# Soft-capped attention followed by a top-one mixture of experts, with norms

A Trainium2 kernel in raw Bass, and a series of changes to it. Each change is traced through the code, then its result is given.

The kernel runs attention over 64 groups, each a pair of heads in one of eight batches of 512 tokens, with scores, P·V and projections on the Tensor engine, tanh and exp on the Scalar engine, normalisation on the Vector engine and pair sums on GpSimd. The bodies run a few groups ahead, and in up to six of every eight groups a step of a batch's residual, layer norm, routing or next-batch preparation is fitted in, sharing the PSUM bank `DEN` and the SBUF buffers `xh`, `ss` and `rs`. GpSimd scatters the routed rows to DRAM, and 46 slot tiles of 128 rows then pass through load, transpose, up projection, SiLU, transpose, down projection and store, with buffers rotating by three. The gathered expert rows are scaled by the routing score, added to `x` and normalised. Counting semaphores order the engines, and `Steps.after` makes an engine wait for its own instruction before it goes on.

## The inputs

The reference program's inputs, by name, type and shape:

~~~text
L0_attn_tokens: float32 [8, 512, 128]
L0_attn_norm_w: float32 [128]
L0_attn_Wq: float32 [128, 1024]
L0_attn_Wkv: float32 [128, 2048]
L0_attn_Wo: float32 [1024, 128]
L0_attn_q_gamma: float32 [16, 64]
L0_attn_k_gamma: float32 [16, 64]
L0_ffn_rms_w: float32 [128]
L0_ffn_gate_w: float32 [8, 128]
L0_ffn_W1: float32 [8, 128, 512]
L0_ffn_b1: float32 [8, 512]
L0_ffn_W2: float32 [8, 512, 128]
L0_ffn_b2: float32 [8, 128]
~~~

## The kernel

This version passes the check below. Parts that the changes do not touch are left out, as marked.

~~~python
from contextlib import ExitStack
import concourse.bass as bass
import concourse.mybir as mybir
F32 = mybir.dt.float32
F32R = mybir.dt.float32r
I32 = mybir.dt.int32
ALU = mybir.AluOpType
ACT = mybir.ActivationFunctionType
AX_X = mybir.AxisListType.X
P = 128
D = 128
HEADS, DH = 16, 64
BATCHES, SEQ = 8, 512
TOKENS = BATCHES * SEQ
PAIRS = HEADS // 2
GROUPS = BATCHES * PAIRS
QT = SEQ // P
TILES = TOKENS // P
EXPERTS, FF = 8, 512
FK = FF // P
PART_TOKEN_TILES = (TILES - QT, QT)
PART_SLOT_TILES = tuple(t + EXPERTS - 1 for t in PART_TOKEN_TILES)
A_TILES, SLOT_TILES = PART_SLOT_TILES[0], sum(PART_SLOT_TILES)
PART_DRAM_TILES = tuple(EXPERTS * t + EXPERTS - 1 for t in PART_TOKEN_TILES)
DRAM_TILES = sum(PART_DRAM_TILES)
LEAD_TILES = 15
ROUND_TILES = 9
LOOP_ROUNDS = (A_TILES - LEAD_TILES) // ROUND_TILES
REST_TILES = range(LEAD_TILES + LOOP_ROUNDS * ROUND_TILES, SLOT_TILES)
ZERO_TILES = 32
ZEROS_STORED = 16 * -(-DRAM_TILES // ZERO_TILES)
CLAMP = 50.0
EPS_ATTN = 1.1920928955078125e-07
EPS_FFN = 1e-6
EPS_LN = 1e-5
TINY = 1e-24
NORM_CHUNKS = [range(0, 4 * QT), range(4 * QT, 7 * QT), range(7 * QT, 8 * QT)]
RSQRT_MAGIC = float(0x5F3759DF)
class Steps:
    def __init__(self, engine, sem):
        self.engine, self.sem, self.n = engine, sem, 0
    def restart(self):
        self.engine.sem_clear(self.sem)
        self.n = 0
    def after(self, instruction):
        instruction.then_inc(self.sem, 1)
        self.n += 1
        self.engine.wait_ge(self.sem, self.n)
def build(nc, tokens, norm_w, wq, wkv, wo, q_gamma, k_gamma, rms_w, gate_w, w1, b1, w2, b2, out):
    sorted_x = nc.dram_tensor("sorted_x", [DRAM_TILES * P, D], F32, kind="Internal").ap()
    sorted_ys = [nc.dram_tensor(f"sorted_y{part}", [n * P, D], F32, kind="Internal").ap()
                 for part, n in enumerate(PART_SLOT_TILES)]
    with ExitStack() as ctx:
        def sb(name, shape, dt=F32):
            return ctx.enter_context(nc.sbuf_tensor(name, shape, dt))
        def sem(name):
            return ctx.enter_context(nc.semaphore(name))
# ... lines 58 to 129 left out
        ra, rb = sq_flat[:, 0:TILES * EXPERTS], sq_flat[:, TILES * EXPERTS:2 * TILES * EXPERTS]
        cmp_n, cmp_s = sq_flat[:, 0:A_TILES * EXPERTS], sq_flat[:, 2 * TILES * EXPERTS:(2 * TILES + A_TILES) * EXPERTS]
        w_f = pr[:, 1, :, :].rearrange("p a b -> p (a b)")[:, 0:PAIRS * 3 * P].rearrange("p (c n) -> p c n", c=PAIRS)
        p0 = pr[:, 0, :, :].rearrange("p a b -> p (a b)")
        p1 = pr[:, 1, :, :].rearrange("p a b -> p (a b)")
        pre = [p0[:, m * FF:(m + 1) * FF] for m in range(3)]
        hid = [p0[:, (3 + m) * FF:(4 + m) * FF] for m in range(3)]
        xs = [p0[:, 6 * FF + m * P:6 * FF + (m + 1) * P] for m in range(3)]
        xst = [p0[:, 6 * FF + (3 + m) * P:6 * FF + (4 + m) * P] for m in range(3)]
        th = [p1[:, m * FF:(m + 1) * FF] for m in range(3)]
        ht_sb = p1[:, 3 * FF:4 * FF]
        ys = [p1[:, 4 * FF + m * P:4 * FF + (m + 1) * P] for m in range(3)]
        yr = at[:].rearrange("p c n -> p (c n)").rearrange("p (t d) -> p t d", d=D)
        ps = ctx.enter_context(nc.psum_tensor("ps", [P, 8, 512], F32))
        S = [ps[:, 2 * k:2 * k + 2, :] for k in range(2)]
        AV, DEN, XA, XB = ps[:, 4, :], ps[:, 5, :], ps[:, 6, :], ps[:, 7, :]
        U = [ps[:, m, :] for m in range(3)]
        HT, Y, XST = ps[:, 3, :], ps[:, 4, 0:D], ps[:, 6, 0:P]
        x0_loaded, x_loaded = sem("x0_loaded"), sem("x_loaded")
# ... lines 149 to 168 left out
        hot_ready, ranked, ranks_copied = sem("hot_ready"), sem("ranked"), sem("ranks_copied")
        slots_ready = sem("slots_ready")
        next_slot_ready, xq_free = sem("next_slot_ready"), sem("xq_free")
        scattered = sem("scattered")
        rows_known, owners_ready = sem("rows_known"), sem("owners_ready")
        shifted_ready, score_exp_done = sem("shifted_ready"), sem("score_exp_done")
        xs_loaded = [sem(f"xs_loaded{m}") for m in range(3)]
        y_stored = [sem(f"y_stored{m}") for m in range(3)]
        xs_transposed, xst_ready, up_done = sem("xs_transposed"), sem("xst_ready"), sem("up_done")
        pre_ready, th_ready, hid_ready = sem("pre_ready"), sem("th_ready"), sem("hid_ready")
        h_transposed, ht_copied, down_done, y_ready = sem("h_transposed"), sem("ht_copied"), sem("down_done"), sem("y_ready")
        gathered = [sem(f"gathered{n}") for n in range(TILES // QT)]
        norm_ready = sem("norm_ready")
        out_ready, out_stored = sem("out_ready"), sem("out_stored")
        block = ctx.enter_context(nc.Block())
        LEAD = 4
        ROUNDS = BATCHES - 1
        def total(i, k, each, plus):
            n = each * k + plus
            return n if i is None else i * (each * PAIRS) + n
        def batch(i, k, plus=0):
            n = k // PAIRS + plus
            return n if i is None else i + n
        def experts(engine, s, n):
            _, values = nc.values_load_multi_w_load_instructions(
                owner[0:1, bass.ds(s, n)], engines=[engine], min_val=0, max_val=EXPERTS - 1)
            return values
        @block.sync
        def _(sp):
# ... lines 198 to 219 left out
            sp.wait_ge(zeros_stored, ZEROS_STORED)
            sp.dma_start(b_1[:].rearrange("p e f -> p (e f)"), b1.to_broadcast([P, EXPERTS * FF])).then_inc(ffn_loaded, 16)
            sp.dma_start(b_2[:].rearrange("p e f -> p (e f)"), b2.to_broadcast([P, EXPERTS * D])).then_inc(ffn_loaded, 16)
            def load(s, m):
# ... lines 224 to 226 left out
            sp.wait_ge(scattered, 16 * PART_TOKEN_TILES[0])
            sp.wait_ge(pv_done, GROUPS - 1)
            sp.wait_ge(sums_ready, GROUPS - 1)
            for m in range(3):
                load(m, m)
# ... lines 232 to 250 left out
        def _(pool):
            steps = Steps(pool, pool_steps)
            nc.gpsimd.memset(ident[:], 0.0).then_inc(made, 1)
            nc.gpsimd.memset(ones[:], 1.0).then_inc(made, 1)
            nc.gpsimd.iota(count_i[:], pattern=[[1, 64]], base=0, channel_multiplier=0).then_inc(made, 1)
            pool.wait_ge(made, 3)
            nc.gpsimd.affine_select(out=ident[:], in_=ident[:], compare_op=ALU.not_equal, fill=1.0, base=0,
                                    pattern=[[-1, P]], channel_multiplier=1).then_inc(consts_ready, 1)
            nc.gpsimd.affine_select(out=before[:], in_=ones[:], compare_op=ALU.is_gt, fill=0.0, base=0,
                                    pattern=[[1, P]], channel_multiplier=-1).then_inc(consts_ready, 1)
            nc.gpsimd.memset(zeros, 0.0).then_inc(zeroed, 1)
            def body(i, k, first=False):
                pair = pr[:, k % 2, :, :]
                pool.wait_ge(exp_done, total(i, k, 2, 1))
                steps.after(nc.gpsimd.tensor_tensor(pair_sums[:, 0, :], pair[:, 0, :], pair[:, 1, :], ALU.add))
                pool.wait_ge(exp_done, total(i, k, 2, 2))
                steps.after(nc.gpsimd.tensor_tensor(pair_sums[:, 1, :], pair[:, 2, :], pair[:, 3, :], ALU.add))
                if not first:
                    pool.wait_ge(den_done, total(i, k, 1, 0))
                nc.gpsimd.tensor_tensor(sums[:], pair_sums[:, 0, :], pair_sums[:, 1, :], ALU.add).then_inc(sums_ready, 1)
                if k % PAIRS == 3 and k > PAIRS:
                    scatter(batch(i, k))
                pool.wait_ge(sums_ready, total(i, k, 1, 1))
            def scatter(n):
                pool.wait_ge(slots_ready, n)
                nc.gpsimd.tensor_tensor(next_slot[:], next_slot[:], incl[:, :, QT - 1], ALU.add).then_inc(next_slot_ready, 1)
                pool.wait_ge(zeros_stored, ZEROS_STORED)
                for t in range(QT):
                    nc.gpsimd.indirect_dma_start(
                        out=sorted_x, out_offset=bass.IndirectOffsetOnAxis(ap=batch_slot[:, t:t + 1], axis=0),
                        in_=xq[:, t, :], in_offset=None).then_inc(scattered, 16)
                pool.wait_ge(scattered, n * (16 * QT))
                pool.sem_inc(xq_free, 1)
            pool.wait_ge(w_split, 2)
            nc.gpsimd.tensor_tensor(w_lo[:, 1:PAIRS, :], w_f[:, 1:PAIRS, :], w_hi[:, 1:PAIRS, :].bitcast(F32),
                                    ALU.subtract).then_inc(w_split, 1)
            for k in range(LEAD):
                body(None, k, first=k == 0)
            with pool.Fori(0, ROUNDS) as i:
                steps.restart()
                for k in range(LEAD, LEAD + PAIRS):
                    body(i, k)
            steps.restart()
            for k in range(GROUPS - LEAD, GROUPS):
                body(None, k)
            scatter(BATCHES)
            first = 0
            for part in range(2):
                stored = A_TILES if part == 0 else SLOT_TILES
                for m in range(3):
                    pool.wait_ge(y_stored[m], 16 * len(range(m, stored, 3)))
                pool.wait_ge(rows_known, part + 1)
                for t in range(first, first + PART_TOKEN_TILES[part]):
                    nc.gpsimd.indirect_dma_start(
                        out=yr[:, t, :], out_offset=None, in_=sorted_ys[part],
                        in_offset=bass.IndirectOffsetOnAxis(ap=row[:, t:t + 1], axis=0)).then_inc(gathered[t // QT], 16)
                first += PART_TOKEN_TILES[part]
        @block.scalar
        def _(act):
            def squares(i, k, first=False):
                act.wait_ge(qk_projected, total(i, k, 1, 1))
                if not first:
# ... lines 313 to 315 left out
            def copy_v(g, half, copies):
                act.wait_ge(v_projected, copies)
                nc.scalar.activation(v[:, g % 4:g % 4 + 2, 2 * half:2 * half + 2, :].rearrange("p g t d -> p t g d"),
                                     DEN.rearrange("p (t g d) -> p t g d", t=2, g=2), ACT.Copy).then_inc(v_copied, 1)
            def tanh(i, k, j):
                act.wait_ge(scored, total(i, k, 4, j + 1))
                nc.scalar.activation(pr[:, k % 2, j, :], S[j % 2].rearrange("p a b -> p (a b)"), ACT.Tanh,
                                     scale=1.0 / CLAMP).then_inc(tanh_done, 1)
            def exps(i, k, half):
                act.wait_ge(tanh_done, total(i, k, 4, 2 * half + 2))
                w = pr[:, k % 2, 2 * half:2 * half + 2, :].rearrange("p a b -> p (a b)")
                nc.scalar.activation(w, w, ACT.Exp, scale=CLAMP / DH ** 0.5).then_inc(exp_done, 1)
            def high(dst, src, scale, done):
                nc.scalar.activation(dst, src, ACT.Copy, scale=scale).then_inc(done, 1)
            def high_q(i, k):
                act.wait_ge(q_transposed, total(i, k, 1, 1))
                high(qt_hi[:, k % 2, :], XB, scale_qk[:, 0, k % PAIRS:k % PAIRS + 1], qt_hi_ready)
            def high_k(i, k):
                act.wait_ge(k_transposed, total(i, k, 1, 1))
                high(kt_hi[:, k % 2, :], XA, scale_qk[:, 1, k % PAIRS:k % PAIRS + 1], kt_hi_ready)
            def high_xt(n):
                act.wait_ge(xt_transposed, n)
                high(xt_hi[:], DEN, norm_col[:, 0:1], xt_hi_ready)
            def router_steps(c, n):
                if c == 1:
                    act.wait_ge(xq_transposed, n)
                    high(xrt[:], DEN, rms_col[:, 0:1], xrt_ready)
                if c == 2:
                    act.wait_ge(logits_done, n)
                    high(batch_logits[:].rearrange("p a b -> p (a b)"), DEN[:, 0:QT * EXPERTS], 1.0, logits_copied)
                if c == 3:
                    act.wait_ge(ranked, n)
                    high(ranks[:].rearrange("p a e t -> p (a e t)"), DEN[:, 0:2 * QT * EXPERTS], 1.0, ranks_copied)
            def body(i, k, first=False, prepare=True, score_next=True):
                c, done = k % PAIRS, k >= PAIRS
                if score_next:
                    if not first:
                        act.wait_ge(pv_done, total(i, k, 1, 0))
                        act.wait_ge(sums_ready, total(i, k, 1, 0))
                    tanh(i, k + 1, 0)
                if prepare:
                    squares(i, k + 2)
                if score_next:
                    tanh(i, k + 1, 1)
                if done and c in (2, 3):
                    router_steps(c, batch(i, k))
                if score_next:
                    exps(i, k + 1, 0)
                    tanh(i, k + 1, 2)
                if prepare:
                    copy_v(k + 2 - k % 2, k % 2, total(i, k, 1, 3))
                    high_q(i, k + 2)
                    high_k(i, k + 2)
                if score_next:
                    tanh(i, k + 1, 3)
                if done and c == 1:
                    router_steps(c, batch(i, k))
                if c == 5 and k < GROUPS - LEAD:
                    high_xt(batch(i, k, 2))
                if score_next:
                    exps(i, k + 1, 1)
            act.wait_ge(made, 2)
            nc.scalar.activation(warm[:], ones[:, 0:1], ACT.Tanh)
            act.wait_ge(w_first_loaded, 48)
            high(w_hi[:, 0, :], w_f[:, 0, :], 1.0, w_split)
            act.wait_ge(cols_loaded, 64)
            high_xt(1)
            act.wait_ge(w_loaded, 48)
# ... lines 384 to 401 left out
                body(None, k, first=k == 0)
            with act.Fori(0, ROUNDS) as i:
                for k in range(LEAD, LEAD + PAIRS):
                    body(i, k)
            for k in range(GROUPS - LEAD, GROUPS):
                body(None, k, prepare=k + 2 < GROUPS, score_next=k + 1 < GROUPS)
            def move_xst(s, m):
                act.wait_ge(xs_transposed, s + 1)
                high(xst[m % 3], XST, rms_col[:, 0:1], xst_ready)
            def tanh_pre(s, m):
                act.wait_ge(pre_ready, s + 1)
                nc.scalar.activation(th[m % 3], pre[m % 3], ACT.Tanh, scale=0.5).then_inc(th_ready, 1)
            def store(s, m, part):
                act.wait_ge(y_ready, s + 1)
                act.dma_start(sorted_ys[part][bass.ds((s - part * A_TILES) * P, P), :], ys[m % 3]).then_inc(y_stored[m % 3], 16)
            def tile(s, m, first=False, ahead2=True, ahead3=True, part=0):
                act.wait_ge(h_transposed, s + 1)
                if not first:
                    act.wait_ge(down_done, s)
                nc.scalar.activation(ht_sb, HT, ACT.Copy, scale=0.5).then_inc(ht_copied, 1)
                if ahead3:
                    move_xst(s + 3, m + 3)
                if ahead2:
                    tanh_pre(s + 2, m + 2)
                if not first:
                    store(s - 1, m + 2, part)
            for s in range(3):
                move_xst(s, s)
            act.wait_ge(pv_done, GROUPS)
            act.wait_ge(sums_ready, GROUPS)
            tanh_pre(0, 0)
            tanh_pre(1, 1)
            for s in range(LEAD_TILES):
                tile(s, s, first=s == 0)
                if s in (8, 9, 12):
                    router_steps({8: 1, 9: 2, 12: 3}[s], BATCHES)
                if s == 12:
                    act.wait_ge(shifted_ready, 1)
                    nc.scalar.activation(rb, ra, ACT.Exp).then_inc(score_exp_done, 1)
            with act.Fori(0, LOOP_ROUNDS) as i:
                for k in range(ROUND_TILES):
# ... lines 443 to 453 left out
        def _(dve):
            V = nc.vector
            steps = Steps(dve, dve_steps)
            def rsqrt(cols):
                y, s, a, b = rs[:, cols], ss[:, cols], na[:, cols], nb[:, cols]
                steps.after(V.tensor_scalar(y.bitcast(I32), s.bitcast(I32), -0.5, RSQRT_MAGIC, ALU.mult, ALU.add))
                steps.after(V.tensor_tensor(a, y, s, ALU.mult))
                steps.after(V.tensor_tensor(b, a, y, ALU.mult))
                steps.after(V.scalar_tensor_tensor(a, b, -10.0 / 3.0, b, ALU.add, ALU.mult))
                steps.after(V.scalar_tensor_tensor(y, a, 5.0, y, ALU.add, ALU.mult))
                steps.after(V.scalar_tensor_tensor(a, y, -0.5 * 0.375 ** 3, s, ALU.mult, ALU.mult))
                steps.after(V.tensor_tensor(b, a, y, ALU.mult))
                steps.after(V.scalar_tensor_tensor(y, b, 1.5 * 0.375, y, ALU.add, ALU.mult))
            HEAD_COLS = slice(0, 16)
            ROW_COLS = slice(16, 16 + QT)
            def rows_squares(rows, eps):
                tmp = den_t[:].rearrange("p (a b) -> p a b", b=D)
                steps.after(V.tensor_tensor(tmp, rows, rows, ALU.mult))
                steps.after(V.tensor_reduce(ss[:, ROW_COLS], tmp, AX_X, ALU.add))
                steps.after(V.tensor_scalar(ss[:, ROW_COLS], ss[:, ROW_COLS], 1.0 / D, eps, ALU.mult, ALU.add))
            def centre(rows):
                steps.after(V.tensor_reduce(ss[:, ROW_COLS], rows, AX_X, ALU.add))
                steps.after(V.tensor_scalar(ss[:, ROW_COLS], ss[:, ROW_COLS], 1.0 / D, None, ALU.mult))
                steps.after(V.tensor_tensor(rows, rows, ss[:, ROW_COLS].unsqueeze(2).to_broadcast([P, QT, D]), ALU.subtract))
            def scale_heads(i, k, first=False):
                dve.wait_ge(squared, total(i, k, 1, 1))
                V.tensor_reduce(ss[:, HEAD_COLS], sq[:].rearrange("p a (h d) -> p (a h) d", d=DH), AX_X,
# ... lines 481 to 486 left out
                for half, bank in enumerate((XA, XB)):
                    V.tensor_tensor(qk[:, 2 * half:2 * half + 2, :].rearrange("p a (h d) -> p (a h) d", d=DH),
                                    bank.rearrange("p (a d) -> p a d", d=DH),
                                    rs[:, 8 * half:8 * half + 8].unsqueeze(2).to_broadcast([P, 8, DH]),
                                    ALU.mult).then_inc(qk_scaled, 1)
            def low(dst, src, scale, hi, done):
                V.scalar_tensor_tensor(dst, src, scale, hi.bitcast(F32), ALU.mult, ALU.subtract).then_inc(done, 1)
            def low_q(i, k):
                dve.wait_ge(qt_hi_ready, total(i, k, 1, 1))
                low(qt_lo[:, k % 2, :], XB, scale_qk[:, 0, k % PAIRS:k % PAIRS + 1], qt_hi[:, k % 2, :], qt_ready)
            def low_k(i, k):
                dve.wait_ge(kt_hi_ready, total(i, k, 1, 1))
                low(kt_lo[:, k % 2, :], XA, scale_qk[:, 1, k % PAIRS:k % PAIRS + 1], kt_hi[:, k % 2, :], kt_ready)
            def low_xt(n):
                dve.wait_ge(xt_hi_ready, n)
                low(xt_lo[:], DEN, norm_col[:, 0:1], xt_hi[:], xt_ready)
            def normalise(i, k):
                dve.wait_ge(den_done, total(i, k, 1, 1))
                steps.after(V.transpose(den_t[:], DEN))
                steps.after(V.reciprocal(den_r[:], den_t[:].rearrange("p (a b) -> p a b", b=32)[:, :, 0]))
                steps.after(V.transpose(den_t[:].rearrange("p (a b) -> p a b", b=32),
                                        den_r[:].unsqueeze(2).to_broadcast([P, SEQ // 32, 32])))
                V.tensor_tensor(at[:, k % PAIRS, :], AV, den_t[:], ALU.mult).then_inc(at_ready, 1)
                dve.wait_ge(at_ready, total(i, k, 1, 1))
            def x_squares(b):
                rows_squares(x[:, bass.ds(b * QT, QT), :], EPS_ATTN)
            def x_hat(b):
                rows = x[:, bass.ds(b * QT, QT), :]
                rsqrt(ROW_COLS)
                V.tensor_tensor(xh[:], rows, rs[:, ROW_COLS].unsqueeze(2).to_broadcast([P, QT, D]),
                                ALU.mult).then_inc(xh_ready, 1)
            def residual(b, n, transposed):
                dve.wait_ge(xt_transposed, transposed)
                dve.wait_ge(wo_done, n)
                V.tensor_tensor(xh[:].rearrange("p a b -> p (a b)"),
                                x[:, bass.ds(b * QT, QT), :].rearrange("p a b -> p (a b)"), DEN,
                                ALU.add).then_inc(x1_ready, 1)
            def layer_norm_1(b):
                steps.after(V.tensor_tensor(x[:, bass.ds(b * QT, QT), :], xh[:],
                                            rs[:, ROW_COLS].unsqueeze(2).to_broadcast([P, QT, D]), ALU.mult))
            def router_squares(b):
                rows_squares(x[:, bass.ds(b * QT, QT), :], EPS_FFN)
            def router_rows(b, n):
                dve.wait_ge(xq_free, n)
                rows = x[:, bass.ds(b * QT, QT), :]
                V.tensor_tensor(xq[:], rows, rs[:, ROW_COLS].unsqueeze(2).to_broadcast([P, QT, D]),
                                ALU.mult).then_inc(xq_ready, 1)
# ... lines 534 to 547 left out
            def assign(b, n):
                flat = lambda a: a.rearrange("p e t -> p (e t)")
                dve.wait_ge(next_slot_ready, n)
                dve.wait_ge(ranks_copied, n)
                steps.after(V.tensor_tensor_scan(flat(incl[:]), flat(carry[:]), flat(tot), 0.0, ALU.mult, ALU.add))
                steps.after(V.tensor_tensor(rank[:], ranks[:, 0, :, :], incl[:], ALU.add))
                steps.after(V.tensor_tensor(rank[:], rank[:], tot, ALU.subtract))
                steps.after(V.tensor_tensor(rank[:], rank[:], next_slot[:].unsqueeze(2).to_broadcast([P, EXPERTS, QT]),
                                            ALU.add))
                steps.after(V.tensor_tensor(rank[:], rank[:], hot[:], ALU.mult))
                steps.after(V.tensor_reduce(slot_f[:], rank[:].rearrange("p e t -> p t e"), AX_X, ALU.add))
                steps.after(V.tensor_copy(slot[:, bass.ds(b * QT, QT)], slot_f[:]))
                V.tensor_copy(batch_slot[:], slot_f[:]).then_inc(slots_ready, 1)
            def body(i, k, prepare=True):
                c, done = k % PAIRS, k >= PAIRS
                n = batch(i, k)
                ahead = k < GROUPS - LEAD
                if c == 1 and done:
                    router_squares(batch(i, k, -1))
                if c == 4 and ahead:
                    x_squares(batch(i, k, 1))
                if prepare:
                    scale_heads(i, k + 2)
                if c == 0 and done:
                    residual(batch(i, k, -1), n, batch(i, k, 1))
                    dve.wait_ge(x1_ready, n)
                    centre(xh[:])
                    rows_squares(xh[:], EPS_LN)
                    rsqrt(ROW_COLS)
                    layer_norm_1(batch(i, k, -1))
                if c == 1 and done:
                    rsqrt(ROW_COLS)
                    router_rows(batch(i, k, -1), n)
                if c == 2 and done:
                    choose(batch(i, k, -1), n)
                if c == 3 and done:
                    assign(batch(i, k, -1), n)
                if c == 4 and ahead:
                    x_hat(batch(i, k, 1))
                if prepare:
                    low_q(i, k + 2)
                    low_k(i, k + 2)
                if c == 5 and ahead:
                    low_xt(batch(i, k, 2))
                normalise(i, k)
            dve.wait_ge(x0_loaded, 16)
            x_squares(0)
            x_hat(0)
            dve.wait_ge(cols_loaded, 64)
            V.tensor_scalar(scale_qk[:], gam[:], 1.0, DH ** 0.5, ALU.add, ALU.mult).then_inc(scale_ready, 1)
            dve.wait_ge(w_split, 1)
            V.tensor_tensor(w_lo[:, 0, :], w_f[:, 0, :], w_hi[:, 0, :].bitcast(F32), ALU.subtract).then_inc(w_first_split, 1)
            low_xt(1)
            V.memset(carry[:], 1.0).then_inc(scale_ready, 1)
            dve.wait_ge(scale_ready, 2)
            V.memset(carry[:, :, 0:1], 0.0)
            dve.wait_ge(made, 3)
# ... lines 605 to 655 left out
            def token_rows(part):
                per_expert, t0 = PART_TOKEN_TILES[part], part * PART_TOKEN_TILES[0]
                base = part * PART_DRAM_TILES[0]
                firsts = first_slots[:, part, :]
                tokens_ = slice(t0, t0 + per_expert)
                te7 = lambda a: a[:, 0:per_expert * (EXPERTS - 1)].rearrange("p (t e) -> p t e", e=EXPERTS - 1)
                by_token = [P, per_expert, EXPERTS - 1]
                steps.after(V.tensor_tensor(te7(ra), slot[:, tokens_].unsqueeze(2).to_broadcast(by_token),
                                            firsts[:, 1:EXPERTS].unsqueeze(1).to_broadcast(by_token), ALU.is_ge))
                steps.after(V.tensor_tensor(te7(rb), te7(ra), n_tiles[:, 0:EXPERTS - 1].unsqueeze(1).to_broadcast(by_token),
                                            ALU.mult))
                steps.after(V.tensor_reduce(row_f[:, tokens_], te7(rb), AX_X, ALU.add))
                steps.after(V.tensor_scalar(row_f[:, tokens_], row_f[:, tokens_], -float(P), -float(base * P),
                                            ALU.mult, ALU.add))
                V.tensor_tensor(row[:, tokens_], row_f[:, tokens_], slot[:, tokens_], ALU.add).then_inc(rows_known, 1)
                dve.wait_ge(rows_known, part + 1)
            for k in range(GROUPS - LEAD, GROUPS):
                body(None, k, prepare=k + 2 < GROUPS)
                if k == GROUPS - 3:
                    slot_tiles(0)
                    token_rows(0)
            dve.wait_ge(ffn_loaded, 64)
            DVE = mybir.EngineType.DVE
            def hidden_pre(s, m, e):
                dve.wait_ge(up_done, s + 1)
                V.tensor_tensor(pre[m % 3], U[m % 3], b_1[:, bass.ds(e, 1), :].rearrange("p a b -> p (a b)"),
                                ALU.add).then_inc(pre_ready, 1)
            def hidden(s, m):
                dve.wait_ge(th_ready, s + 1)
                V.scalar_tensor_tensor(hid[m % 3], th[m % 3], 1.0, pre[m % 3], ALU.add, ALU.mult).then_inc(hid_ready, 1)
            def tile_out(s, m, e, stored=None):
                dve.wait_ge(down_done, s + 1)
                if stored is not None:
                    dve.wait_ge(y_stored[m % 3], stored)
                V.tensor_tensor(ys[m % 3], Y, b_2[:, bass.ds(e, 1), :].rearrange("p a b -> p (a b)"),
                                ALU.add).then_inc(y_ready, 1)
            def tile(s, k, known, stored=None, before=True, ahead1=True, ahead2=True, ahead3=True):
                if before:
                    tile_out(s - 1, k + 2, known[k - 1], stored)
                if ahead1:
                    hidden(s + 1, k + 1)
                if ahead3:
                    known[k + 3], = experts(DVE, s + 3, 1)
                if ahead2:
                    hidden_pre(s + 2, k + 2, known[k + 2])
            def router_softmax():
                te = lambda a: a.rearrange("p (t e) -> p t e", e=EXPERTS)
                V.tensor_tensor(te(ra), logits[:], top[:].unsqueeze(2).to_broadcast([P, TILES, EXPERTS]),
                                ALU.subtract).then_inc(shifted_ready, 1)
            def top_score():
                dve.wait_ge(score_exp_done, 1)
                steps.after(V.tensor_reduce(score[:], rb.rearrange("p (t e) -> p t e", e=EXPERTS), AX_X, ALU.add))
                steps.after(V.reciprocal(score[:], score[:]))
            def row_stats(b):
                tiles = range(b * QT, (b + 1) * QT)
                dve.wait_ge(gathered[b], 16 * QT)
                for t in tiles:
                    last = V.scalar_tensor_tensor(yr[:, t, :], yr[:, t, :], score[:, t:t + 1], x[:, t, :], ALU.mult, ALU.add)
                steps.after(last)
                for t in tiles:
                    last = V.bn_stats(stats[:, t - tiles.start, :], yr[:, t, :])
                steps.after(last)
                for t in tiles:
                    last = V.bn_aggr(mv[:, t, :], stats[:, t - tiles.start, :])
                steps.after(last)
            known = dict(enumerate(experts(DVE, 0, 3)))
            hidden_pre(0, 0, known[0])
            hidden(0, 0)
            hidden_pre(1, 1, known[1])
            last = BATCHES - 1
            residual(last, BATCHES, BATCHES)
            dve.wait_ge(x1_ready, BATCHES)
            for s in range(LEAD_TILES):
                if s == 1:
                    centre(xh[:])
                if s == 2:
                    rows_squares(xh[:], EPS_LN)
                if s in (3, 6):
# ... lines 734 to 750 left out
            with dve.Fori(0, LOOP_ROUNDS) as i:
                s0 = i * ROUND_TILES + LEAD_TILES
                known = dict(zip(range(-1, 3), experts(DVE, s0 - 1, 4)))
                for k in range(ROUND_TILES):
                    tile(s0 + k, k, known, stored=i * (16 * ROUND_TILES // 3) + 16 * ((LEAD_TILES + k - 1) // 3),
                         ahead3=k + 1 < ROUND_TILES)
            s0 = REST_TILES.start
            known = dict(zip(range(s0 - 1, s0 + 3), experts(DVE, s0 - 1, 4)))
            early = {39: 0, 41: 1, 43: 2, 45: 3}
            for s in REST_TILES:
                if s == A_TILES + 1:
                    token_rows(1)
                tile(s, s, known, stored=16 * ((s - 1) // 3), ahead1=s + 1 < SLOT_TILES, ahead2=s + 2 < SLOT_TILES,
                     ahead3=s + 3 < SLOT_TILES)
                if s in early:
                    row_stats(early[s])
            tile_out(SLOT_TILES - 1, SLOT_TILES - 1, known[SLOT_TILES - 1], stored=16 * ((SLOT_TILES - 1) // 3))
            for n, tiles in enumerate(NORM_CHUNKS):
                w = slice(tiles.start, tiles.stop)
                for b in range(tiles.start // QT, tiles.stop // QT):
                    if b not in early.values():
                        row_stats(b)
# ... lines 773 to 777 left out
        def _(pe):
            mm = nc.tensor.matmul
            def split_mm(out_, lhs_hi, lhs_lo, rhs_hi, rhs_lo):
                mm(out_, lhs_lo, rhs_hi, start=True, stop=False)
                mm(out_, lhs_hi, rhs_lo, start=False, stop=False)
                return mm(out_, lhs_hi, rhs_hi, start=False, stop=True)
            def project_qk(i, k, b, first=False):
                pe.wait_ge(xt_ready, b)
                if not first:
# ... lines 787 to 794 left out
            def project_v(k, half):
                c = k % PAIRS
                for t in (0, 1):
                    rows = slice((2 * half + t) * P, (2 * half + t + 1) * P)
                    last = split_mm(DEN[:, t * 2 * P:(t + 1) * 2 * P], xt_hi[:, rows], xt_lo[:, rows],
                                    w_hi[:, c:c + 2, 2 * P:3 * P], w_lo[:, c:c + 2, 2 * P:3 * P])
                last.then_inc(v_projected, 1)
            def transpose_qk(i, k):
                pe.wait_ge(qk_scaled, total(i, k, 2, 2))
                for bank, cols, done in ((XB, slice(0, P), q_transposed), (XA, slice(P, 2 * P), k_transposed)):
                    for t in range(QT):
                        last = nc.tensor.transpose(bank[:, t * P:(t + 1) * P], qk[:, t, cols], ident[:])
                    last.then_inc(done, 1)
            def scores(i, k, j, fresh=False):
                if j == 0:
                    pe.wait_ge(qt_ready, total(i, k, 1, 1))
                    pe.wait_ge(kt_ready, total(i, k, 1, 1))
                if not fresh:
                    pe.wait_ge(tanh_done, total(i, k, 4, j - 1))
                for n, (keys_, queries) in enumerate(((kt_lo, qt_hi), (kt_hi, qt_lo), (kt_hi, qt_hi))):
                    for h in range(2):
                        rows = slice(DH * h, DH * (h + 1))
                        last = mm(S[j % 2][:, h, :], keys_[rows, k % 2, j * P:(j + 1) * P], queries[rows, k % 2, :],
                                  start=n == 0, stop=n == 2)
                last.then_inc(scored, 1)
            def pv(i, k, j, first=False):
                if j % 2 == 0:
                    pe.wait_ge(exp_done, total(i, k, 2, j // 2 + 1))
                if j == 0:
                    if first:
                        pe.wait_ge(v_copied, 2)
                    else:
                        pe.wait_ge(at_ready, total(i, k, 1, 0))
                for h in range(2):
                    last = mm(AV[DH * h:DH * (h + 1), :], v[:, k % 4, j, DH * h:DH * (h + 1)],
                              pr[:, k % 2, j, h * SEQ:(h + 1) * SEQ], start=j == 0, stop=j == QT - 1)
                if j == QT - 1:
                    last.then_inc(pv_done, 1)
# ... lines 833 to 838 left out
            def output_projection(n):
# ... lines 840 to 843 left out
                last.then_inc(wo_done, 1)
            def transpose_rows(rows, done):
                for t in range(QT):
                    last = nc.tensor.transpose(DEN[:, t * P:(t + 1) * P], rows[:, t, :], ident[:])
                last.then_inc(done, 1)
            def router_logits(n):
                pe.wait_ge(xrt_ready, n)
# ... lines 851 to 854 left out
            def rank_tokens(n):
                pe.wait_ge(hot_ready, n)
                w, hots = QT * EXPERTS, hot[:].rearrange("p e t -> p (e t)")
                mm(DEN[:, 0:w], before[:], hots, start=True, stop=True)
                mm(DEN[:, w:2 * w], ones[:], hots, start=True, stop=True).then_inc(ranked, 1)
            def body(i, k, first=False):
                c, done = k % PAIRS, k >= PAIRS
                prepare, score_next = k + 2 < GROUPS, k + 1 < GROUPS
                n = batch(i, k)
                if score_next:
                    scores(i, k + 1, 0)
                if prepare:
                    project_qk(i, k + 2, batch(i, k + 2, 1))
                if score_next:
                    scores(i, k + 1, 1)
                pv(i, k, 0, first)
                if c == 0 and done:
                    output_projection(n)
                if c == 2 and done:
                    router_logits(n)
                if c == 3 and done:
                    rank_tokens(n)
                pv(i, k, 1)
                if score_next:
                    scores(i, k + 1, 2)
                pv(i, k, 2)
                if done and c in (0, 2, 3):
                    pe.wait_ge({0: x1_ready, 2: logits_copied, 3: ranks_copied}[c], n)
                if prepare:
                    project_v(k + 2 - k % 2, k % 2)
                    transpose_qk(i, k + 2)
                if score_next:
                    scores(i, k + 1, 3)
                if prepare:
                    pe.wait_ge(v_copied, total(i, k, 1, 3))
                if c == 1 and done:
                    pe.wait_ge(xq_ready, n)
                    transpose_rows(xq, xq_transposed)
                if c == 5 and k < GROUPS - LEAD:
                    pe.wait_ge(xh_ready, batch(i, k, 2))
                    transpose_rows(xh, xt_transposed)
                pv(i, k, 3)
                if c == 1 and done:
                    pe.wait_ge(xrt_ready, n)
                if c == 5 and k < GROUPS - LEAD:
                    pe.wait_ge(xt_ready, batch(i, k, 2))
                softmax_sums(i, k)
            pe.wait_ge(consts_ready, 2)
            pe.wait_ge(xh_ready, 1)
            transpose_rows(xh, xt_transposed)
            pe.wait_ge(w_first_split, 1)
# ... lines 906 to 913 left out
            scores(None, 0, 2)
            pe.wait_ge(v_copied, 1)
            project_v(0, 1)
            scores(None, 0, 3)
# ... lines 918 to 925 left out
            PE = mybir.EngineType.PE
            def transpose_x(m, loaded):
                pe.wait_ge(xs_loaded[m % 3], loaded)
                nc.tensor.transpose(XST, xs[m % 3], ident[:]).then_inc(xs_transposed, 1)
            def up(s, m, e, fresh=False):
                pe.wait_ge(xst_ready, s + 1)
                if not fresh:
                    pe.wait_ge(pre_ready, s - 2)
                mm(U[m % 3], xst[m % 3], w_1[:, bass.ds(e, 1), :].rearrange("p a b -> p (a b)"),
                   start=True, stop=True).then_inc(up_done, 1)
            def tile(s, k, known, loaded=None, first=False, ahead2=True, ahead3=True):
                m = k % 3
                pe.wait_ge(hid_ready, s + 1)
                if not first:
                    pe.wait_ge(ht_copied, s)
                for f in range(FK):
                    last = nc.tensor.transpose(HT[:, f * P:(f + 1) * P], hid[m][:, f * P:(f + 1) * P], ident[:])
                last.then_inc(h_transposed, 1)
                if ahead2:
                    up(s + 2, m + 2, known[k + 2], fresh=first)
                if loaded is not None:
                    pe.wait_ge(xst_ready, s + 3)
                    transpose_x(m + 3, loaded)
                if ahead3:
                    known[k + 3], = experts(PE, s + 3, 1)
                pe.wait_ge(ht_copied, s + 1)
                if not first:
                    pe.wait_ge(y_ready, s)
                for f in range(FK):
                    last = mm(Y, ht_sb[:, f * P:(f + 1) * P],
                              w_2[:, bass.ds(known[k], 1), f * D:(f + 1) * D].rearrange("p a b -> p (a b)"),
                              start=f == 0, stop=f == FK - 1)
                last.then_inc(down_done, 1)
# ... lines 959 to 966 left out
            up(1, 1, known[1], fresh=True)
            pe.wait_ge(at_ready, GROUPS)
            output_projection(BATCHES)
            for s in range(LEAD_TILES):
# ... lines 971 to 989 left out
_ORDER = ["tokens", "norm_w", "wq", "wkv", "wo", "q_gamma", "k_gamma", "rms_w", "gate_w", "w1", "b1", "w2", "b2"]
def kernel(L0_attn_tokens, L0_attn_norm_w, L0_attn_Wq, L0_attn_Wkv, L0_attn_Wo, L0_attn_q_gamma,
# ... lines 992 to 995 left out
    def column(a):
        return np.ascontiguousarray(np.asarray(a).reshape(-1, P).T)
# ... lines 998 to 1006 left out
    args = [nc.dram_tensor(f"in_{n}", arrays[n].shape, F32, kind="ExternalInput").ap() for n in _ORDER]
    out = nc.dram_tensor("out", [TOKENS, D], F32, kind="ExternalOutput").ap()
# ... lines 1009 to 1012 left out
~~~

## The check

Each version is built for the chip and then run in the instruction-level simulator with its race detector on. The run must end, and the outputs must be finite and agree with the reference within bounds. A version can fail by a data race (a PSUM bank conflict among them), a semaphore race, a deadlock, NaN or inf, wrong values, a read of memory that it has not written, or a refusal by the build. The simulator fills memory that was never written with NaN and refuses most reads of bytes that still belong to an earlier tile.

## Change 1, to the kernel above

~~~diff
--- before.py
+++ after.py
@@ -366,12 +366,12 @@
                     copy_v(k + 2 - k % 2, k % 2, total(i, k, 1, 3))
                     high_q(i, k + 2)
                     high_k(i, k + 2)
+                if c == 5 and k < GROUPS - LEAD:
+                    high_xt(batch(i, k, 2))
                 if score_next:
                     tanh(i, k + 1, 3)
                 if done and c == 1:
                     router_steps(c, batch(i, k))
-                if c == 5 and k < GROUPS - LEAD:
-                    high_xt(batch(i, k, 2))
                 if score_next:
                     exps(i, k + 1, 1)
             act.wait_ge(made, 2)
@@ -512,7 +512,6 @@
                 rows_squares(x[:, bass.ds(b * QT, QT), :], EPS_ATTN)
             def x_hat(b):
                 rows = x[:, bass.ds(b * QT, QT), :]
-                rsqrt(ROW_COLS)
                 V.tensor_tensor(xh[:], rows, rs[:, ROW_COLS].unsqueeze(2).to_broadcast([P, QT, D]),
                                 ALU.mult).then_inc(xh_ready, 1)
             def residual(b, n, transposed):
@@ -583,15 +582,20 @@
                 if c == 3 and done:
                     assign(batch(i, k, -1), n)
                 if c == 4 and ahead:
-                    x_hat(batch(i, k, 1))
+                    rsqrt(ROW_COLS)
                 if prepare:
                     low_q(i, k + 2)
                     low_k(i, k + 2)
+                if c == 0 and done:
+                    layer_norm_1(batch(i, k, -1))
+                if c == 4 and ahead:
+                    x_hat(batch(i, k, 1))
                 if c == 5 and ahead:
                     low_xt(batch(i, k, 2))
                 normalise(i, k)
             dve.wait_ge(x0_loaded, 16)
             x_squares(0)
+            rsqrt(ROW_COLS)
             x_hat(0)
             dve.wait_ge(cols_loaded, 64)
             V.tensor_scalar(scale_qk[:], gam[:], 1.0, DH ** 0.5, ALU.add, ALU.mult).then_inc(scale_ready, 1)
@@ -883,6 +887,10 @@
                 if prepare:
                     project_v(k + 2 - k % 2, k % 2)
                     transpose_qk(i, k + 2)
+                if c == 5 and k < GROUPS - LEAD:
+                    pe.wait_ge(v_copied, total(i, k, 1, 3))
+                    pe.wait_ge(xh_ready, batch(i, k, 2))
+                    transpose_rows(xh, xt_transposed)
                 if score_next:
                     scores(i, k + 1, 3)
                 if prepare:
@@ -890,9 +898,6 @@
                 if c == 1 and done:
                     pe.wait_ge(xq_ready, n)
                     transpose_rows(xq, xq_transposed)
-                if c == 5 and k < GROUPS - LEAD:
-                    pe.wait_ge(xh_ready, batch(i, k, 2))
-                    transpose_rows(xh, xt_transposed)
                 pv(i, k, 3)
                 if c == 1 and done:
                     pe.wait_ge(xrt_ready, n)
~~~

The change takes `rsqrt` out of `x_hat`, runs `x_hat` after `low_k`, adds a second `layer_norm_1` call there, and moves the `xh` transposes and `high_xt` ahead of the fourth scores and tanh. Two things are to be checked: whether `DEN` is free of the V projection before the transposes of `xh` write it, and whether `xh` and `rs` hold the same values at both `layer_norm_1` calls.

`copy_v` in body k waits for `v_projected` at `total(i, k, 1, 3)`, reads `DEN` and adds one to `v_copied`. The new `pe.wait_ge(v_copied, total(i, k, 1, 3))` asks for the same number, 8 at k = 5 of the first trip, so the V projection has been read out when the transposes of `xh` start. No circle arises: on the Scalar queue `copy_v` precedes `high_xt`, and `xh_ready` 2 comes from body 4. The transposes precede `scores(i, k + 1, 3)` just as `high_xt` precedes the tanh of those scores. `pe.wait_ge(xt_ready, batch(i, k, 2))` still holds `softmax_sums` back.

At `c == 0` the block fills `xh` by `residual` and `centre`, and `rs[:, ROW_COLS]` by `rsqrt`. Up to the second `layer_norm_1` only `low_q` and `low_k` run, writing `qt_lo` and `kt_lo`. `layer_norm_1` reads `xh` and `rs` and writes `x`, so the second call stores the same rows again.

Before the loop `rsqrt(ROW_COLS)` now stands between `x_squares(0)` and `x_hat(0)`, and at `c == 4` it precedes `x_hat`.

Verdict: it passes the check.

Result: the version passed the check.

## Change 2, to the kernel above

~~~diff
--- before.py
+++ after.py
@@ -583,7 +583,7 @@
                 if c == 3 and done:
                     assign(batch(i, k, -1), n)
                 if c == 4 and ahead:
-                    x_hat(batch(i, k, 1))
+                    rsqrt(ROW_COLS)
                 if prepare:
                     low_q(i, k + 2)
                     low_k(i, k + 2)
~~~

The change replaces the call of `x_hat` at `c == 4` in the Vector engine's `body` by a call of `rsqrt(ROW_COLS)`. Two things are to be checked: whether `xh` holds the next batch's normalised rows when `transpose_rows` reads it at `c == 5`, and whether `xh_ready` reaches the count `batch(i, k, 2)` for which the Tensor engine waits.

`x_hat(0)`, ahead of the loop, writes batch 0's normalised rows to `xh` and raises `xh_ready` to 1. At k = 4 the body now runs `rsqrt(ROW_COLS)`, which writes `rs`, `na` and `nb`. So at k = 5 `xh` still holds batch 0's rows, and the transposes would feed the next batch's projections with the wrong tokens. That fault is not reached, because a wait stands in front of `transpose_rows(xh, xt_transposed)`.

The wait is `pe.wait_ge(xh_ready, batch(i, k, 2))`. At k = 5 in the first trip it asks for 0 + 0 + 2 = 2. The `then_inc(xh_ready, 1)` sits in `x_hat`, and the call at `c == 4` was the one to bring the second count, so the semaphore stays at 1.

The Tensor engine stops there with `xt_transposed` at 1. The Scalar engine reaches `high_xt(2)` and waits for `xt_transposed` 2. The Vector engine passes `low_q` and `low_k` and stops in `low_xt(2)`, which needs `xt_hi_ready` 2 from `high_xt(2)`. Its `normalise` stands behind that wait, so no engine can move: a deadlock.

Verdict: it deadlocks.

Result: the version deadlocked.

~~~text
DeadlockException: Deadlock detected!
simulate(): machine quiescent with 29 timeline(s) still parked — deadlock:
  core 0 I-1018: parked on SemWait { wait: SyncWait { sync_type: semaphore, id: 117, ant_name: Some("xt_transposed"), wait_mode: sem_ge_reg, wait_value: None, wait_reg: Some("Activation_tmp_1015") }, receive_overhead_ns: 8 }
  core 0 I-1020: parked on DeviceAcquire { device: Engine { engine: Activation, component: WAIT_STAGE }, role: OTHER, parts: DeviceParts { mask: 65535, mode: 0 } }
  core 0 I-1022: parked on DeviceAcquire { device: Engine { engine: Activation, component: WAIT_STAGE }, role: OTHER, parts: DeviceParts { mask: 65535, mode: 0 } }
[cut]
~~~

## Change 3, on top of change 1

~~~diff
--- before.py
+++ after.py
@@ -573,7 +573,6 @@
                     centre(xh[:])
                     rows_squares(xh[:], EPS_LN)
                     rsqrt(ROW_COLS)
-                    layer_norm_1(batch(i, k, -1))
                 if c == 1 and done:
                     rsqrt(ROW_COLS)
                     router_rows(batch(i, k, -1), n)
~~~

The change deletes the `layer_norm_1` call that directly follows `rsqrt(ROW_COLS)` at `c == 0` and keeps the call after `low_k`. Two things are to be checked: whether `xh` and `rs[:, ROW_COLS]` stay unchanged from that `rsqrt` to the remaining call, and whether `x` holds the normalised rows before `router_squares` reads them at `c == 1`.

At `c == 0`, `scale_heads` runs before the block, so what follows `rsqrt(ROW_COLS)` up to the remaining `layer_norm_1` is `low_q` and `low_k`. Each issues one `low`, writing `qt_lo` or `kt_lo` and reading `XB` or `XA`, `scale_qk` and the high part. Neither writes `xh` or `rs`. The next `x_hat` in the body, which refills `xh`, stands under `c == 4`, four groups later. `xh` was last written by `centre` and `rs` by the eighth step of `rsqrt`, both under `steps.after`, so both have landed. The Trainium skill's VectorE page says the per-instruction drain alone does not give that; the semaphore wait does. The waits inside `low_q` and `low_k` do not need the moved store either: the Tensor engine asks for `x1_ready`, raised by `residual` earlier.

`layer_norm_1` wraps its write of `x` in `steps.after`, so the Vector engine waits for it before `normalise` of this body. `router_squares` is the first call of the next body, `c == 1`, on the same engine and the same batch's slice. It reads the normalised rows.

Verdict: it passes the check.

Result: the version passed the check.

## Change 4, to the kernel above

~~~diff
--- before.py
+++ after.py
@@ -574,7 +574,6 @@
                     centre(xh[:])
                     rows_squares(xh[:], EPS_LN)
                     rsqrt(ROW_COLS)
-                    layer_norm_1(batch(i, k, -1))
                 if c == 1 and done:
                     rsqrt(ROW_COLS)
                     router_rows(batch(i, k, -1), n)
~~~

The change deletes the `layer_norm_1` call at `c == 0` in the Vector engine's `body`, after the `rsqrt(ROW_COLS)` on the residual rows. Two things are to be checked: whether `x` holds the normalised residual rows when `router_squares` and `router_rows` read it, and whether `row_stats` adds those same rows from `x` to the gathered expert outputs.

`residual` reads `x` and the projection in `DEN` and writes their sum to `xh`. `centre` subtracts the mean in `xh`, and `rsqrt` puts the inverse roots in `rs`. `layer_norm_1` was the step that multiplied the two and stored the product to `x[:, bass.ds(b * QT, QT), :]`. Without it that slice keeps the tokens as they were before attention. At `c == 1` `router_squares` squares these tokens and `router_rows` scales them into `xq`, so the router and the scatter work on tokens without the attention term. Three groups later `x_hat` overwrites `xh` (for batch 6 the last `residual` does so), and the batch's attention result is gone.

`row_stats` computes `yr` times `score` plus `x[:, t, :]`, so it adds the same unattended tokens to the expert rows before `bn_stats`. The block at `c == 0` serves batches 0 to 6, one per trip of the seven rounds, so seven of eight batches lose the attention term and the first layer norm.

The deleted `steps.after` takes its increment and its wait away together, so the run ends with finite but wrong values.

Verdict: it gives wrong values.

Result: the version gave wrong values.

~~~text
output 0 (8, 512, 128): relative error 6.267e-01 (under 2e-2 is asked for); farthest at (0, 79, 122): 1.875884771347046 for -2.9717226028442383
~~~
